# A change to a kernel

A Trainium2 kernel in Tile for eight cores. Each change is traced through the code before it is run; then its result is given, and at the end why.

## The reference

~~~python
import numpy as np
import jax
import jax.numpy as jnp
def _softmax(x, axis=-1):
    return jax.nn.softmax(x, axis=axis)
def _gelu(x):
    return jax.nn.gelu(x, approximate=True)
def _silu(x):
    return jax.nn.silu(x)
def _sigmoid(x):
    return jax.nn.sigmoid(x)
def _layernorm(x, axis=-1, eps=1e-05):
    m = jnp.mean(x, axis=axis, keepdims=True)
    v = jnp.var(x, axis=axis, keepdims=True)
    return (x - m) / jnp.sqrt(v + eps)
def _scatter_add(tgt, idx, src, axis=0):
    return tgt.at[idx].add(src)
def _segment_sum(src, seg, n):
    return jax.ops.segment_sum(src, seg, n)
kernel_name = 'mk_seq_postln_d1_jaxref_r8_3b742f'
def setup_float32(seed: int=0):
    np.random.seed(seed)
    _w = jnp.asarray
    def _L0_attn_setup():
        import jax, jax.numpy as jnp
        import numpy as np
        D_MODEL = 128
        N_HEADS = 16
        D_HEAD = D_MODEL // N_HEADS
        GN_EPS = 1e-05
        key = jax.random.key(0)
        ks = jax.random.split(key, 5)
        B, T = (2, 256)
        s = 1.0 / np.sqrt(D_MODEL)
        x = jax.random.normal(ks[0], (B, T, D_MODEL), dtype=jnp.float32)
        W_q = jax.random.normal(ks[1], (D_MODEL, D_MODEL), dtype=jnp.float32) * s
        W_k = jax.random.normal(ks[2], (D_MODEL, D_MODEL), dtype=jnp.float32) * s
        W_v = jax.random.normal(ks[3], (D_MODEL, D_MODEL), dtype=jnp.float32) * s
        W_o = jax.random.normal(ks[4], (D_MODEL, D_MODEL), dtype=jnp.float32) * s
        gn_weight = jnp.ones((D_MODEL,), dtype=jnp.float32)
        gn_bias = jnp.zeros((D_MODEL,), dtype=jnp.float32)
        return {'x': x, 'W_q': W_q, 'W_k': W_k, 'W_v': W_v, 'W_o': W_o, 'gn_weight': gn_weight, 'gn_bias': gn_bias}
    _L0_attn_in = _L0_attn_setup()
    def _L0_ffn_setup():
        import jax, jax.numpy as jnp
        import numpy as np
        TOP_K = 2
        NUM_EXPERTS = 8
        DIM = 128
        HIDDEN = 352
        BS, SLEN = (2, 128)
        def _grouped_ffn(x, w1, w2, w3, counts):
            num_experts = w1.shape[0]
            ends = jnp.cumsum(counts)
            starts = ends - counts
            t = jnp.arange(x.shape[0])
            out = jnp.zeros((x.shape[0], w2.shape[-1]), x.dtype)
            for e in range(num_experts):
                m = ((t >= starts[e]) & (t < ends[e])).astype(x.dtype)[:, None]
                xe = x * m
                h = jax.nn.silu(xe @ w1[e]) * (xe @ w3[e])
                out = out + h @ w2[e] * m
            return out
        key = jax.random.key(0)
        k = jax.random.split(key, 5)
        std = 0.02
        return {'x': jax.random.normal(k[0], (BS, SLEN, DIM), jnp.float32), 'gate_w': jax.random.normal(k[1], (NUM_EXPERTS, DIM), jnp.float32) * std, 'expert_bias': jnp.zeros((NUM_EXPERTS,), jnp.float32), 'w1': jax.random.normal(k[2], (NUM_EXPERTS, DIM, HIDDEN), jnp.float32) * std, 'w2': jax.random.normal(k[3], (NUM_EXPERTS, HIDDEN, DIM), jnp.float32) * std, 'w3': jax.random.normal(k[4], (NUM_EXPERTS, DIM, HIDDEN), jnp.float32) * std}
    _L0_ffn_in = _L0_ffn_setup()
    _d = {'L0_attn_x': _L0_attn_in['x'], 'L0_attn_W_q': _L0_attn_in['W_q'], 'L0_attn_W_k': _L0_attn_in['W_k'], 'L0_attn_W_v': _L0_attn_in['W_v'], 'L0_attn_W_o': _L0_attn_in['W_o'], 'L0_attn_gn_weight': _L0_attn_in['gn_weight'], 'L0_attn_gn_bias': _L0_attn_in['gn_bias'], 'L0_ffn_gate_w': _L0_ffn_in['gate_w'], 'L0_ffn_expert_bias': _L0_ffn_in['expert_bias'], 'L0_ffn_w1': _L0_ffn_in['w1'], 'L0_ffn_w2': _L0_ffn_in['w2'], 'L0_ffn_w3': _L0_ffn_in['w3']}
    _x0 = _d['L0_attn_x']
    _d['L0_attn_x'] = jax.random.normal(jax.random.fold_in(jax.random.key(0), 1), (2, 1024, 128), dtype=_x0.dtype)
    del _x0
    return _d
def reference_float32(L0_attn_x, L0_attn_W_q, L0_attn_W_k, L0_attn_W_v, L0_attn_W_o, L0_attn_gn_weight, L0_attn_gn_bias, L0_ffn_gate_w, L0_ffn_expert_bias, L0_ffn_w1, L0_ffn_w2, L0_ffn_w3):
    def _L0_attn_ref(x, W_q, W_k, W_v, W_o, gn_weight, gn_bias):
        import jax, jax.numpy as jnp
        import numpy as np
        D_MODEL = 128
        N_HEADS = 16
        D_HEAD = D_MODEL // N_HEADS
        GN_EPS = 1e-05
        B, T, _ = x.shape
        H, Dh = (N_HEADS, D_HEAD)
        q = (x @ W_q.T).reshape(B, T, H, Dh)
        k = (x @ W_k.T).reshape(B, T, H, Dh)
        v = (x @ W_v.T).reshape(B, T, H, Dh)
        gammas = jnp.asarray([1.0 - 2.0 ** (-5.0 - i) for i in range(H)], dtype=jnp.float32)
        idx = jnp.arange(T, dtype=jnp.float32)
        diff = idx[:, None] - idx[None, :]
        decay = jnp.where(diff >= 0, gammas[:, None, None] ** jnp.maximum(diff, 0.0), 0.0)
        scale = jnp.sqrt(jnp.asarray(Dh, dtype=x.dtype))
        qk = jnp.einsum('bthd,bshd->bhts', q, k)
        attn = qk * decay[None] / scale
        y = jnp.einsum('bhts,bshd->bthd', attn, v)
        yg = y.transpose(0, 2, 3, 1)
        mean = yg.mean(axis=(2, 3), keepdims=True)
        var = yg.var(axis=(2, 3), keepdims=True)
        yn = (yg - mean) / jnp.sqrt(var + GN_EPS)
        yn = yn * gn_weight.reshape(1, H, Dh, 1) + gn_bias.reshape(1, H, Dh, 1)
        y = yn.transpose(0, 3, 1, 2).reshape(B, T, H * Dh)
        return y @ W_o.T
    def _L0_ffn_ref(x, gate_w, expert_bias, w1, w2, w3):
        import jax, jax.numpy as jnp
        import numpy as np
        TOP_K = 2
        NUM_EXPERTS = 8
        DIM = 128
        HIDDEN = 352
        BS, SLEN = (2, 128)
        def _grouped_ffn(x, w1, w2, w3, counts):
            num_experts = w1.shape[0]
            ends = jnp.cumsum(counts)
            starts = ends - counts
            t = jnp.arange(x.shape[0])
            out = jnp.zeros((x.shape[0], w2.shape[-1]), x.dtype)
            for e in range(num_experts):
                m = ((t >= starts[e]) & (t < ends[e])).astype(x.dtype)[:, None]
                xe = x * m
                h = jax.nn.silu(xe @ w1[e]) * (xe @ w3[e])
                out = out + h @ w2[e] * m
            return out
        bs, slen, dim = x.shape
        num_experts = gate_w.shape[0]
        xf = x.reshape(bs * slen, dim)
        scores = jax.nn.softmax((xf @ gate_w.T).astype(jnp.float32), axis=-1)
        _, sel = jax.lax.top_k(scores + expert_bias, TOP_K)
        top_scores = jnp.take_along_axis(scores, sel, axis=1).reshape(-1)
        sel_flat = sel.reshape(-1)
        counts = jnp.zeros((num_experts,), jnp.int32).at[sel_flat].add(1)
        order = jnp.argsort(sel_flat, stable=True)
        top_scores_sorted = top_scores[order]
        token_idx = order // TOP_K
        routed = xf[token_idx] * top_scores_sorted[:, None].astype(xf.dtype)
        routed_out = _grouped_ffn(routed, w1, w2, w3, counts)
        out = jnp.zeros_like(xf).at[token_idx].add(routed_out)
        return out.reshape(bs, slen, dim)
    x = L0_attn_x
    x = _layernorm(x + _L0_attn_ref(x, L0_attn_W_q, L0_attn_W_k, L0_attn_W_v, L0_attn_W_o, L0_attn_gn_weight, L0_attn_gn_bias), axis=-1)
    x = _layernorm(x + _L0_ffn_ref(x, L0_ffn_gate_w, L0_ffn_expert_bias, L0_ffn_w1, L0_ffn_w2, L0_ffn_w3), axis=-1)
    return x
_drawn_inputs = setup_float32
def setup_float32(seed=0):
    import zlib
    import numpy as np
    out = dict(_drawn_inputs(seed))
    spreads = {'L0_attn_gn_weight': (1.0, 0.2),
     'L0_attn_gn_bias': (0.0, 0.1),
     'L0_ffn_expert_bias': (0.0, 0.8)}
    factors = {'L0_ffn_gate_w': 8.0, 'L0_ffn_w1': 8.0, 'L0_ffn_w2': 8.0, 'L0_ffn_w3': 8.0}
    for name, (base, spread) in spreads.items():
        noise = np.random.default_rng([zlib.crc32(name.encode()), seed]).standard_normal(out[name].shape)
        drawn = base * np.exp(spread * noise) if base else spread * noise
        out[name] = jnp.asarray(drawn.astype(out[name].dtype))
    for name, factor in factors.items():
        out[name] = (out[name] * factor).astype(out[name].dtype)
    return out
def setup_inputs():
    return {k: jnp.asarray(v).astype(jnp.bfloat16) for k, v in setup_float32(0).items()}
def reference(**inputs):
    out = reference_float32(**{k: v.astype(jnp.float32) for k, v in inputs.items()})
    return jax.tree.map(lambda v: v.astype(jnp.bfloat16), out)
~~~

## The kernel

This version passes the check below.

~~~python
import numpy as np
import ml_dtypes
import concourse.bass as bass
from concourse import mybir
BF = mybir.dt.bfloat16
F32 = mybir.dt.float32
ALU = mybir.AluOpType
ACTF = mybir.ActivationFunctionType
AX = mybir.AxisListType
H, DH, D, E, HID = 16, 8, 128, 8, 352
G8 = [list(range(8))]
def input_shard_spec():
    return {"L0_attn_x": ("core_a", ("core_b", "hbm"), None)}
def _pack(parts):
    cols, off, pos = [], {}, 0
    for name, a in parts:
        b = np.ascontiguousarray(a).view(np.uint16).reshape(128, -1)
        off[name] = (pos, b.shape[1], a.dtype == np.float32)
        pos += b.shape[1]
        cols.append(b)
    return np.ascontiguousarray(np.concatenate(cols, axis=1)).view(np.float32), off
def _consts():
    bf, f4 = ml_dtypes.bfloat16, np.float32
    gam = np.array([1.0 - 2.0 ** (-5.0 - i) for i in range(H)], dtype=np.float64)
    lg = np.log(gam)
    ch = np.arange(D)
    hh = ch // DH
    bm = (hh[:, None] == hh[None, :]).astype(np.float64)
    cm = np.eye(D) - 1.0 / D
    t = np.arange(256)
    dq = np.exp(lg[hh][:, None] * t[None, :])
    qm = ((ch[:, None] % 32) // 8 == np.arange(4)[None, :]).astype(np.float64)
    s = np.arange(128)
    dk = np.exp(-lg[None, None, :] * (s[:, None, None] + 128.0 * np.arange(2)[None, :, None]))
    wt = np.zeros((D, 8, 8))
    for p in range(8):
        for r in range(8):
            if r // 4 == p // 4 and r < p:
                wt[:, p, r] = np.exp(lg[hh] * 256.0 * (p - r))
    ss = np.arange(128) % 64
    cau = (np.arange(64)[None, :] >= ss[:, None]).astype(np.float64)
    t1 = _pack([("dk", dk.reshape(128, 32).astype(f4)), ("qm", qm.astype(f4)), ("dq", dq.astype(bf)), ("bm", bm.astype(bf))])
    t2 = _pack([("wt", wt.reshape(128, 64).astype(f4)), ("gm", (bm / 8192.0).astype(f4)), ("cau", cau.astype(bf)), ("cm", cm.astype(bf))])
    return t1, t2
def bc(ap, axis, n):
    a = ap.unsqueeze(axis)
    sh = list(a.shape)
    sh[axis] = n
    return a.to_broadcast(sh)
def kernel(tc, ins, outs):
    nc = tc.nc
    V, S, P, T, SP = nc.vector, nc.scalar, nc.gpsimd, nc.tensor, nc.sync
    ET = mybir.EngineType
    out = outs[0]
    (t1_np, o1), (t2_np, o2) = _consts()
    t1_d = nc.inline_tensor(t1_np, name="t1_tab")
    t2_d = nc.inline_tensor(t2_np, name="t2_tab")
    pidv = V.partition_id()
    x = ins["L0_attn_x"].rearrange("b t c -> (b t) c")
    with tc.sbuf_pool(name="sb", bufs=1) as sb, tc.psum_pool(name="ps", bufs=1) as ps:
        def st(shape, dt, name):
            return sb.tile(shape, dt, name=name)
        def bank(tag, name, shape=(128, 512), dt=F32):
            return ps.tile(list(shape), dt, name=name, tag=tag)
        ug = st([128, 8, 8], F32, "ug")
        stall = st([128, 8, 4], F32, "stall")
        ev = [st([128, 8, 128], BF, f"ev{i}") for i in range(2)]
        with tc.collective(replica_groups=G8, shared_outs=[ug[:], stall[:], ev[0][:], ev[1][:]], sems=4) as cc, \
                tc.manual_schedule(engines={ET.PE, ET.Activation, ET.DVE, ET.SP}):
            sems = cc.sems
            S.preload_act_table_set("natural_log_exp_and_others")
            xs0 = st([128, 2, 128], BF, "xs0")
            SP.dma_start(out=xs0[:], in_=x.rearrange("(i p) c -> p i c", p=128))
            wr = {k: st([128, 128], BF, "w" + k) for k in "qkvo"}
            t1 = st([128, t1_np.shape[1]], F32, "t1")
            t2 = st([128, t2_np.shape[1]], F32, "t2")
            def tab(tile, off, name):
                p, n, f = off[name]
                a = tile[:, p // 2:(p + n) // 2]
                return a if f else a.bitcast(BF)
            SP.dma_start(out=wr["k"][:], in_=ins["L0_attn_W_k"][:, :])
            SP.dma_start(out=wr["v"][:], in_=ins["L0_attn_W_v"][:, :])
            SP.dma_start(out=t1[:], in_=t1_d[:, :])
            SP.dma_start(out=wr["q"][:], in_=ins["L0_attn_W_q"][:, :])
            SP.dma_start(out=t2[:], in_=t2_d[:, :])
            SP.dma_start(out=wr["o"][:], in_=ins["L0_attn_W_o"][:, :])
            w1 = st([128, 8, HID], BF, "w1")
            w3 = st([128, 8, HID], BF, "w3")
            w2a = st([128, 8, 256], BF, "w2a")
            w2b = st([96, 8, 128], BF, "w2b")
            w1s, w3s, w2 = ins["L0_ffn_w1"].rearrange("e c h -> c e h"), ins["L0_ffn_w3"].rearrange("e c h -> c e h"), ins["L0_ffn_w2"]
            gw = st([8, 128], BF, "gw")
            gn = st([128, 2], BF, "gn")
            eb = st([128, 8], BF, "eb")
            SP.dma_start(out=gw[:], in_=ins["L0_ffn_gate_w"][:, :])
            SP.dma_start(out=gn[:, 0:1], in_=ins["L0_attn_gn_weight"][:].unsqueeze(1))
            SP.dma_start(out=gn[:, 1:2], in_=ins["L0_attn_gn_bias"][:].unsqueeze(1))
            SP.dma_start(out=eb[:], in_=ins["L0_ffn_expert_bias"][:].partition_broadcast(128))
            dk = tab(t1, o1, "dk").rearrange("p (c h) -> p c h", c=2)
            qm, dq, bm = (tab(t1, o1, n) for n in ("qm", "dq", "bm"))
            wtall, gmat, cau, cmat = (tab(t2, o2, n) for n in ("wt", "gm", "cau", "cm"))
            idt = st([128, 128], BF, "idt")
            ident = idt[:]
            P.memset(ident, 1.0)
            P.affine_select(out=ident, in_=ident, compare_op=ALU.is_equal, fill=0.0, base=0, pattern=[[-1, 128]], channel_multiplier=1)
            v4 = st([128, 2, 4, 4, 32], BF, "v4")
            V.memset(v4[:], 0.0)
            epsv = st([128, 2], F32, "epsv")
            V.memset(epsv[:, 0:1], 1e-5 * 1024)
            V.memset(epsv[:, 1:2], 0.0)
            epst = st([128, 1], F32, "epst")
            V.memset(epst[:], 1e-5)
            mh = st([128, 1], F32, "mh")
            V.memset(mh[:], -0.5)
            on = st([128, 128], BF, "on")
            V.memset(on[:], 1.0)
            tpx = bank("b0", "tpx", (128, 2, 128), BF)
            for i in range(2):
                T.transpose(tpx[:, i, :], xs0[:, i, :], ident)
            xT = st([128, 256], BF, "xT")
            V.tensor_copy(xT[:], tpx[:].rearrange("p i c -> p (i c)"))
            wT = st([128, 3, 128], BF, "wT")
            tpw = {}
            for j, k in enumerate("kvq"):
                tpw[k] = bank(f"b{[1, 2, 7][j]}", "tp" + k, (128, 128), BF)
                T.transpose(tpw[k][:], wr[k][:], ident)
                if k != "q":
                    S.activation(wT[:, j, :], tpw[k][:], ACTF.Copy)
            kv = [bank(f"b{3 + i}", f"kv{i}", (128, 256)) for i in range(2)]
            for i in range(2):
                T.matmul(kv[i][:], xT[:, 128 * i:128 * i + 128], wT[:, 0:2, :].rearrange("p a c -> p (a c)"), start=True, stop=True)
            kd = st([128, 2, 128], BF, "kd")
            vb = st([128, 2, 128], BF, "vb")
            for i in range(2):
                V.tensor_tensor(kd[:, i, :].rearrange("p (h d) -> p h d", h=H), kv[i][:, 0:128].rearrange("p (h d) -> p h d", h=H), bc(dk[:, i, :], 2, DH), ALU.mult)
                S.activation(vb[:, i, :], kv[i][:, 128:256], ACTF.Copy, scale=float(8.0 ** -0.5))
            S.activation(wT[:, 2, :], tpw["q"][:], ACTF.Copy)
            for j in range(4):
                P.tensor_copy(v4[:, :, :, j, 8 * j:8 * j + 8], vb[:].rearrange("p c (g r) -> p c g r", g=4)[:, :, :, 8 * j:8 * j + 8])
            up3 = bank("b7", "up3", (128, 128))
            T.matmul(up3[:], kd[:, 0, :], vb[:, 0, :], start=True, stop=False)
            T.matmul(up3[:], kd[:, 1, :], vb[:, 1, :], start=False, stop=True)
            qp = bank("b5", "qp", (128, 256))
            T.matmul(qp[:], wT[:, 2, :], xT[:], start=True, stop=True)
            tk = bank("b6", "tk", (128, 2, 128), BF)
            for i in range(2):
                T.transpose(tk[:, i, :], kd[:, i, :], ident)
            up = bank("b0", "up", (128, 3, 128))
            T.matmul(up[:, 1, :], kd[:, 0, :], vb[:, 0, :], start=True, stop=True)
            T.matmul(up[:, 2, :], kd[:, 0, :], vb[:, 0, :], start=True, stop=False)
            T.matmul(up[:, 2, :], kd[0:64, 1, :], vb[0:64, 1, :], start=False, stop=True)
            T.matmul(up[:, 0, :], kd[0:64, 0, :], vb[0:64, 0, :], start=True, stop=True)
            um = st([128, 128], F32, "um")
            V.tensor_tensor(um[:], up3[:], bm, ALU.mult)
            uc = st([128, 8], F32, "uc")
            V.tensor_reduce(uc[:], um[:].rearrange("p (h d) -> p d h", h=H), AX.X, ALU.add)
            n0 = cc.remote_dma_broadcast_einops(ug[:], uc[:], remote_sem=sems[0], repeat="R p f -> S p R f")
            qd = st([128, 256], BF, "qd")
            V.tensor_tensor(qd[:], qp[:], dq, ALU.mult)
            kT = st([128, 256], BF, "kT")
            S.activation(kT[:], tk[:].rearrange("p i c -> p (i c)"), ACTF.Copy)
            qe = st([128, 4, 256], BF, "qe")
            for j in (0, 1, 2):
                V.tensor_scalar(qe[:, j, :], qd[:], qm[:, j:j + 1], None, op0=ALU.mult)
            S.activation(qe[:, 3, :], qd[:], ACTF.Copy, scale=qm[:, 3:4])
            S.dma_start(out=w1[:, 0:4, :], in_=w1s[:, 0:4, :])
            S.dma_start(out=w3[:, 0:4, :], in_=w3s[:, 0:4, :])
            pg = [bank(f"b{1 + g}", f"pg{g}", (128, 2, 4, 64)) for g in range(4)]
            pb = [st([128, 2, 4, 64], BF, f"pb{g}") for g in range(4)]
            pr = [st([128, 2, 4, 64], BF, f"pr{g}") for g in range(2)]
            for c in range(2):
                for g in range(4):
                    for hf in range(2):
                        o = 128 * c + 64 * hf
                        T.matmul(pg[g][64 * hf:64 * hf + 64, c], kT[32 * g:32 * g + 32, o:o + 64], qe[32 * g:32 * g + 32, :, o:o + 64],
                                 start=True, stop=True, tile_position=(32 * g, 64 * hf))
            cs = st([128, 3, 128], BF, "cs")
            V.tensor_tensor(cs[:], up[:], bc(bm, 1, 3), ALU.mult)
            def pmask(g, src):
                V.tensor_tensor(pb[g][:].rearrange("p c j t -> p (c j) t"), src, bc(cau, 1, 8), ALU.mult)
            for g in (2, 3):
                S.activation(pr[g - 2][:], pg[g][:], ACTF.Copy)
            pmask(0, pg[0][:].rearrange("p c j t -> p (c j) t"))
            pmask(2, pr[0][:].rearrange("p c j t -> p (c j) t"))
            pmask(1, pg[1][:].rearrange("p c j t -> p (c j) t"))
            pmask(3, pr[1][:].rearrange("p c j t -> p (c j) t"))
            y = [bank(f"b{5 + hf}", f"y{hf}", (128, 2, 64)) for hf in range(2)]
            qdv = qd[:].rearrange("p (c f t) -> p c f t", c=2, f=2)
            def ymm(gs):
                for c in range(2):
                    for j in range(4):
                        for g in gs:
                            for hf in range(2):
                                T.matmul(y[hf][32 * g:32 * g + 32, c, :], v4[64 * hf:64 * hf + 64, c, g, j, :], pb[g][64 * hf:64 * hf + 64, c, j, :],
                                         start=(c == 0 and j == 0), stop=False, skip_group_check=True, tile_position=(64 * hf, 32 * g))
            ymm((0, 2))
            ymm((1, 3))
            T.matmul(y[1][:, 0, :], cs[:, 0, :], qdv[:, 0, 1, :], start=False, stop=False, skip_group_check=True)
            T.matmul(y[0][:, 1, :], cs[:, 1, :], qdv[:, 1, 0, :], start=False, stop=False, skip_group_check=True)
            T.matmul(y[1][:, 1, :], cs[:, 2, :], qdv[:, 1, 1, :], start=False, stop=False, skip_group_check=True)
            cc.wait_inc(sems[0], n0, acquire=[ug[:]])
            sw = st([128, 8, 8], F32, "sw")
            V.tensor_tensor(sw[:], ug[:], bc(wtall[:, bass.ds(pidv * 8, 8)], 2, 8), ALU.mult)
            s0 = st([128, 8], F32, "s0")
            V.tensor_reduce(s0[:], sw[:].rearrange("p r d -> p d r"), AX.X, ALU.add)
            sbk = st([128, 16, 8], BF, "sbk")
            V.tensor_tensor(sbk[:], bm.rearrange("p (h d) -> p h d", h=H), bc(s0[:], 1, H), ALU.mult)
            for hf in range(2):
                T.matmul(y[hf][:], sbk[:].rearrange("p h d -> p (h d)"), qdv[:, :, hf, :], start=False, stop=True, skip_group_check=True)
            sg = st([128, 4], F32, "sg")
            ysb = st([128, 2, 2, 64], BF, "ysb")
            jk = st([128, 2, 64], BF, "jk")
            for hf in range(2):
                S.activation(jk[:], y[hf][:], ACTF.Square, accum_out=sg[:, hf:hf + 1])
            for hf in (1, 0):
                V.tensor_scalar(ysb[:, :, hf, :], y[hf][:], 1.0, None, op0=ALU.mult, op1=ALU.add, accum_out=sg[:, 2 + hf:3 + hf])
            n1 = cc.remote_dma_broadcast_einops(stall[:], sg[:], remote_sem=sems[1], repeat="R p f -> S p R f")
            rx = st([128, 144], BF, "rx")
            P.tensor_copy(rx[:, 0:128], cmat)
            gT = st([128, 8], BF, "gT")
            gtp = bank("b0", "gtp", (128, 8), BF)
            T.transpose(gtp[:], gw[:], ident[0:8, 0:8])
            S.activation(gT[:], gtp[:], ACTF.Copy)
            cgp = bank("b7", "cgp", (128, 8))
            T.matmul(cgp[:], cmat, gT[:], start=True, stop=True)
            S.activation(rx[:, 128:136], cgp[:], ACTF.Copy)
            V.tensor_tensor(rx[:, 136:144], cgp[:], rx[:, 128:136], ALU.subtract)
            wo = bank("b0", "wo", (128, 136))
            T.matmul(wo[:, 128:136], wr["o"][:], rx[:, 136:144], start=True, stop=False, skip_group_check=True)
            T.matmul(wo[:], wr["o"][:], rx[:, 0:136], start=False, stop=True, skip_group_check=True)
            woc = st([128, 144], BF, "woc")
            wog = st([128, 144], BF, "wog")
            S.activation(woc[:, 0:136], wo[:], ACTF.Copy)
            V.tensor_tensor(woc[:, 136:144], wo[:, 128:136], woc[:, 128:136], ALU.subtract)
            V.tensor_scalar(wog[:, 0:136], wo[:], gn[:, 0:1], None, op0=ALU.mult)
            V.scalar_tensor_tensor(wog[:, 136:144], wo[:, 128:136], gn[:, 0:1], wog[:, 128:136], op0=ALU.mult, op1=ALU.subtract)
            gnb = st([128, 128], BF, "gnb")
            V.tensor_scalar(gnb[:], on[:], gn[:, 1:2], None, op0=ALU.mult)
            R = [bank(f"b{1 + i}", f"R{i}", (128, 136)) for i in range(2)]
            def racc(i, lhs, rhs, first=False, last=False):
                T.matmul(R[i][:, 128:136], lhs, rhs[:, 136:144], start=first, stop=False, skip_group_check=True)
                T.matmul(R[i][:], lhs, rhs[:, 0:136], start=False, stop=last, skip_group_check=True)
            for i in range(2):
                racc(i, xT[:, 128 * i:128 * i + 128], rx, first=True)
                racc(i, gnb[:], woc)
            mv = bank("b3", "mv", (128, 2))
            T.matmul(mv[:], gmat, epsv[:], start=True, stop=False)
            S.dma_start(out=w1[:, 4:8, :], in_=w1s[:, 4:8, :])
            S.dma_start(out=w3[:, 4:8, :], in_=w3s[:, 4:8, :])
            S.dma_start(out=w2a[:], in_=w2[:, 0:256, :].rearrange("e (p k) d -> p e (k d)", k=2))
            S.dma_start(out=w2b[:], in_=w2[:, 256:352, :].rearrange("e p d -> p e d"))
            cc.wait_inc(sems[1], n1, acquire=[stall[:]])
            red = st([128, 2], F32, "red")
            V.tensor_reduce(red[:], stall[:, bass.ds((pidv // 4) * 4, 4), :].rearrange("p r (f a) -> p f r a", f=2), AX.XY, ALU.add)
            T.matmul(mv[:], gmat, red[:], start=False, stop=True)
            nv = st([128, 1], F32, "nv")
            V.tensor_scalar(nv[:], mv[:, 1:2], mv[:, 1:2], mv[:, 0:1], op0=ALU.mult, op1=ALU.subtract)
            lv = st([128, 1], F32, "lv")
            rs_ = st([128, 1], F32, "rs_")
            S.activation(lv[:], nv[:], ACTF.Ln, scale=-1.0)
            S.activation(rs_[:], lv[:], ACTF.Exp, scale=-0.5)
            yn = st([128, 256], BF, "yn")
            V.tensor_scalar(yn[:], ysb[:].rearrange("p c f t -> p (c f t)"), mv[:, 1:2], rs_[:], op0=ALU.subtract, op1=ALU.mult)
            for i in range(2):
                racc(i, yn[:, 128 * i:128 * i + 128], wog, last=True)
            warm = bank("b7", "warm", (128, 512))
            def heat(n):
                for _ in range(n):
                    T.matmul(warm[:, 0:128], idt[:], on[:], start=True, stop=True, skip_group_check=True)
            heat(12)
            ssq = st([128, 2], F32, "ssq")
            jk2 = st([128, 128], BF, "jk2")
            rsb = st([128, 2, 128], BF, "rsb")
            mx = st([128, 2], F32, "mx")
            le = st([128, 2, 8], F32, "le")
            ex = st([128, 2, 8], F32, "ex")
            den = st([128, 2], F32, "den")
            for i in range(2):
                S.activation(jk2[:], R[i][:, 0:128], ACTF.Square, scale=float(128.0 ** -0.5), accum_out=ssq[:, i:i + 1])
            for i in (1, 0):
                V.tensor_reduce(mx[:, i:i + 1], R[i][:, 128:136], AX.X, ALU.max)
                V.tensor_scalar(le[:, i, :], R[i][:, 128:136], mx[:, i:i + 1], None, op0=ALU.subtract)
                V.tensor_copy(rsb[:, i, :], R[i][:, 0:128])
            lss = st([128, 2], F32, "lss")
            rstd = st([128, 2], F32, "rstd")
            S.activation(lss[:], ssq[:], ACTF.Ln, bias=epst[:])
            S.activation(rstd[:], lss[:], ACTF.Exp, scale=-0.5)
            for i in range(2):
                S.activation(ex[:, i, :], le[:, i, :], ACTF.Exp, scale=rstd[:, i:i + 1], accum_out=den[:, i:i + 1])
            S.preload_act_table(ACTF.Silu)
            bi = st([128, 2, 8], F32, "bi")
            m8 = st([128, 2, 8], F32, "m8")
            sx = st([128, 2, 8], F32, "sx")
            fac = st([128, 2], F32, "fac")
            xn = st([128, 2, 128], BF, "xn")
            x2 = st([128, 2, 128], BF, "x2")
            dg = st([128, 2, 8, 128], BF, "dg")
            xe = st([128, 2, 8, 128], BF, "xe")
            def route(i):
                P.tensor_scalar(x2[:, i, :], rsb[:, i, :], rstd[:, i:i + 1], None, op0=ALU.mult)
                V.reciprocal(fac[:, i:i + 1], den[:, i:i + 1])
                P.tensor_scalar(xn[:, i, :], x2[:, i, :], fac[:, i:i + 1], None, op0=ALU.mult)
                V.scalar_tensor_tensor(bi[:, i, :], eb[:], den[:, i:i + 1], ex[:, i, :], op0=ALU.mult, op1=ALU.add)
                V.max(m8[:, i, :], bi[:, i, :])
                V.scalar_tensor_tensor(sx[:, i, :], bi[:, i, :], m8[:, i, 1:2], ex[:, i, :], op0=ALU.is_ge, op1=ALU.mult)
            def diag(eng, i, e):
                eng.tensor_scalar(dg[:, i, e, :], ident, sx[:, i, e:e + 1], None, op0=ALU.mult)
            def expand(i, pr_, tag):
                xp = bank(tag, "xp", (128, 2, 128))
                T.matmul(xp[:], xn[:, i, :], dg[:, i, 2 * pr_:2 * pr_ + 2, :], start=True, stop=True)
                S.activation(xe[:, i, 2 * pr_:2 * pr_ + 2, :], xp[:], ACTF.Copy)
            route(0)
            for e in range(8):
                diag(V, 0, e)
            for p_ in range(4):
                expand(0, p_, f"b{3 + p_}")
            route(1)
            for e in range(8):
                diag(P, 1, e)
            O = [bank("b7", "O0", (128, 128)), bank("b0", "O1", (128, 128))]
            nblk = 0
            pend = None
            def drain(p):
                i, blk, w, hh, last = p
                for m, (e, k) in enumerate(blk):
                    wd = w2b[:, e, :] if k == 2 else w2a[:, e, 128 * k:128 * k + 128]
                    T.matmul(O[i][:], hh[0:w, m, :], wd, start=False, stop=(last and m == len(blk) - 1))
            def finish_tile(i):
                b6 = st([128, 6], F32, f"b6_{i}")
                b2 = st([128, 2], F32, f"b2_{i}")
                r2 = st([128, 2], F32, f"r2_{i}")
                V.bn_stats(b6[:], O[i][:])
                V.bn_aggr(b2[:], b6[:])
                if i == 0:
                    V.tensor_scalar(r2[:, 0:1], b2[:, 1:2], 1e-5, None, op0=ALU.add)
                    P.tensor_tensor(r2[:, 1:2], r2[:, 0:1], mh[:], ALU.pow)
                else:
                    S.activation(r2[:, 1:2], b2[:, 1:2], ACTF.Abs_reciprocal_sqrt, bias=epst[:])
                fo = st([128, 128], BF, f"fo{i}")
                V.tensor_scalar(fo[:], O[i][:], b2[:, 0:1], r2[:, 1:2], op0=ALU.subtract, op1=ALU.mult)
                n = cc.remote_dma_broadcast_einops(ev[i][:], fo[:], remote_sem=sems[2 + i], repeat="R p f -> S p R f")
                cc.wait_inc(sems[2 + i], n, acquire=[ev[i][:]])
                SP.dma_start(out=out.rearrange("b t c -> (b t) c").rearrange("(r i p) c -> i p r c", r=8, i=2, p=128)[i], in_=ev[i][:])
            for i in range(2):
                T.matmul(O[i][:], ident, x2[:, i, :], start=True, stop=False)
                for q in range(2):
                    blocks = [[(4 * q + a, k) for a in (0, 1) for k in (0, 1)], [(4 * q + a, k) for a in (2, 3) for k in (0, 1)], [(4 * q + a, 2) for a in range(4)]]
                    for bi_, blk in enumerate(blocks):
                        w = 96 if blk[0][1] == 2 else 128
                        par = nblk % 3
                        gp = bank(f"b{1 + 2 * par}", "gp", (128, 4, 128))
                        upp = bank(f"b{2 + 2 * par}", "upp", (128, 4, 128))
                        for dst, wgt in ((gp, w1), (upp, w3)):
                            for m, (e, k) in enumerate(blk):
                                ws = wgt[:, e, 256:352] if k == 2 else wgt[:, e, k:256:2]
                                T.matmul(dst[0:w, m, :], ws, xe[:, i, e, :], start=True, stop=True)
                        sg_ = sb.tile([128, 4, 128], BF, name="sg_", tag="sg_", bufs=3)
                        hh = sb.tile([128, 4, 128], BF, name="hh", tag="hh", bufs=3)
                        last = q == 1 and bi_ == 2
                        hs = [(0, 2), (2, 4)] if (i == 1 and last) else [(0, 4)]
                        for a, b in hs:
                            S.activation(sg_[0:w, a:b], gp[0:w, a:b], ACTF.Silu)
                            V.tensor_tensor(hh[0:w, a:b], upp[0:w, a:b], sg_[0:w, a:b], ALU.mult)
                        if pend is not None:
                            drain(pend)
                            if pend[4]:
                                finish_tile(pend[0])
                        pend = (i, blk, w, hh, last)
                        nblk += 1
                        if i == 0 and nblk in (3, 4, 5, 6):
                            expand(1, nblk - 3, "b0")
            S.preload_act_table(ACTF.Abs_reciprocal_sqrt)
            drain(pend)
            finish_tile(1)
~~~

## The check

Each version is built for the chip and then run in the instruction-level simulator with its race detector on. The run must end, and the outputs must be finite and agree with the reference within bounds. A version can fail by a data race, a semaphore race, a deadlock, NaN or inf, wrong values, a read of memory that it has not written, or a refusal by the build. The simulator fills memory that was never written with NaN and refuses most reads of bytes that still belong to an earlier tile. Tile gives a tile its slot at its first write; tiles of one tag take their slots in the order in which the code first writes them, while other ready work may be reordered; a deadlock over slots is found when the kernel is built. The race detector takes semaphore waits and drains, with what follows from them, as order. Queue order serves between TensorE's matmuls and transposes, except in the row-tile case below; on another engine it does not order a compute instruction's write after an earlier compute instruction's read, whatever the distance. It also counts as data races, when nothing orders them, two engines on one PSUM bank and 32-partition quadrant, reads included; two matmuls from different row tiles of one tiling mode into one bank and quadrant; and two Pool instructions in which different Q7 cores both read or both write the same 16 partitions, the cores being counted from each operand's start partition. A wait on an engine's compute instruction covers its earlier compute instructions. Most reads of SBUF or PSUM bytes last written under another tensor's name are refused, padding included.

## Change 1, to the kernel above

~~~diff
--- before.py
+++ after.py
@@ -119,30 +119,35 @@
                 T.transpose(tpx[:, i, :], xs0[:, i, :], ident)
             xT = st([128, 256], BF, "xT")
             V.tensor_copy(xT[:], tpx[:].rearrange("p i c -> p (i c)"))
-            wT = st([128, 3, 128], BF, "wT")
-            tpw = {}
-            for j, k in enumerate("kvq"):
-                tpw[k] = bank(f"b{[1, 2, 7][j]}", "tp" + k, (128, 128), BF)
-                T.transpose(tpw[k][:], wr[k][:], ident)
-                if k != "q":
-                    S.activation(wT[:, j, :], tpw[k][:], ACTF.Copy)
-            kv = [bank(f"b{3 + i}", f"kv{i}", (128, 256)) for i in range(2)]
-            for i in range(2):
-                T.matmul(kv[i][:], xT[:, 128 * i:128 * i + 128], wT[:, 0:2, :].rearrange("p a c -> p (a c)"), start=True, stop=True)
+            wT = {k: st([128, 128], BF, "wT" + k) for k in "kvq"}
+            def wtrans(k, tag):
+                tpw = bank(tag, "tp" + k, (128, 128), BF)
+                T.transpose(tpw[:], wr[k][:], ident)
+                return tpw
+            tpk = wtrans("k", "b1")
+            S.activation(wT["k"][:], tpk[:], ACTF.Copy)
+            tpv = wtrans("v", "b2")
+            S.activation(wT["v"][:], tpv[:], ACTF.Copy)
+            Kp = bank("b1", "Kp", (128, 2, 128))
+            Vp = bank("b2", "Vp", (128, 2, 128))
+            for dst, k in ((Kp, "k"), (Vp, "v")):
+                for i in range(2):
+                    T.matmul(dst[:, i, :], xT[:, 128 * i:128 * i + 128], wT[k][:], start=True, stop=True)
+            tpq = wtrans("q", "b6")
             kd = st([128, 2, 128], BF, "kd")
             vb = st([128, 2, 128], BF, "vb")
-            for i in range(2):
-                V.tensor_tensor(kd[:, i, :].rearrange("p (h d) -> p h d", h=H), kv[i][:, 0:128].rearrange("p (h d) -> p h d", h=H), bc(dk[:, i, :], 2, DH), ALU.mult)
-                S.activation(vb[:, i, :], kv[i][:, 128:256], ACTF.Copy, scale=float(8.0 ** -0.5))
-            S.activation(wT[:, 2, :], tpw["q"][:], ACTF.Copy)
+            V.tensor_tensor(kd[:].rearrange("p c (h d) -> p (c h) d", h=H), Kp[:].rearrange("p c (h d) -> p (c h) d", h=H),
+                            bc(dk.rearrange("p c h -> p (c h)"), 2, DH), ALU.mult)
+            S.activation(vb[:], Vp[:], ACTF.Copy, scale=float(8.0 ** -0.5))
+            S.activation(wT["q"][:], tpq[:], ACTF.Copy)
             for j in range(4):
                 P.tensor_copy(v4[:, :, :, j, 8 * j:8 * j + 8], vb[:].rearrange("p c (g r) -> p c g r", g=4)[:, :, :, 8 * j:8 * j + 8])
             up3 = bank("b7", "up3", (128, 128))
             T.matmul(up3[:], kd[:, 0, :], vb[:, 0, :], start=True, stop=False)
             T.matmul(up3[:], kd[:, 1, :], vb[:, 1, :], start=False, stop=True)
             qp = bank("b5", "qp", (128, 256))
-            T.matmul(qp[:], wT[:, 2, :], xT[:], start=True, stop=True)
-            tk = bank("b6", "tk", (128, 2, 128), BF)
+            T.matmul(qp[:], wT["q"][:], xT[:], start=True, stop=True)
+            tk = bank("b3", "tk", (128, 2, 128), BF)
             for i in range(2):
                 T.transpose(tk[:, i, :], kd[:, i, :], ident)
             up = bank("b0", "up", (128, 3, 128))
@@ -150,6 +155,9 @@
             T.matmul(up[:, 2, :], kd[:, 0, :], vb[:, 0, :], start=True, stop=False)
             T.matmul(up[:, 2, :], kd[0:64, 1, :], vb[0:64, 1, :], start=False, stop=True)
             T.matmul(up[:, 0, :], kd[0:64, 0, :], vb[0:64, 0, :], start=True, stop=True)
+            gT = st([128, 8], BF, "gT")
+            gtp = bank("b6", "gtp", (128, 8), BF)
+            T.transpose(gtp[:], gw[:], ident[0:8, 0:8])
             um = st([128, 128], F32, "um")
             V.tensor_tensor(um[:], up3[:], bm, ALU.mult)
             uc = st([128, 8], F32, "uc")
@@ -159,10 +167,15 @@
             V.tensor_tensor(qd[:], qp[:], dq, ALU.mult)
             kT = st([128, 256], BF, "kT")
             S.activation(kT[:], tk[:].rearrange("p i c -> p (i c)"), ACTF.Copy)
+            S.activation(gT[:], gtp[:], ACTF.Copy)
             qe = st([128, 4, 256], BF, "qe")
             for j in (0, 1, 2):
                 V.tensor_scalar(qe[:, j, :], qd[:], qm[:, j:j + 1], None, op0=ALU.mult)
             S.activation(qe[:, 3, :], qd[:], ACTF.Copy, scale=qm[:, 3:4])
+            upr = st([128, 3, 128], BF, "upr")
+            cs = st([128, 3, 128], BF, "cs")
+            S.activation(upr[:], up[:], ACTF.Copy)
+            P.tensor_tensor(cs[:], upr[:], bc(bm, 1, 3), ALU.mult)
             S.dma_start(out=w1[:, 0:4, :], in_=w1s[:, 0:4, :])
             S.dma_start(out=w3[:, 0:4, :], in_=w3s[:, 0:4, :])
             pg = [bank(f"b{1 + g}", f"pg{g}", (128, 2, 4, 64)) for g in range(4)]
@@ -174,16 +187,27 @@
                         o = 128 * c + 64 * hf
                         T.matmul(pg[g][64 * hf:64 * hf + 64, c], kT[32 * g:32 * g + 32, o:o + 64], qe[32 * g:32 * g + 32, :, o:o + 64],
                                  start=True, stop=True, tile_position=(32 * g, 64 * hf))
-            cs = st([128, 3, 128], BF, "cs")
-            V.tensor_tensor(cs[:], up[:], bc(bm, 1, 3), ALU.mult)
-            def pmask(g, src):
-                V.tensor_tensor(pb[g][:].rearrange("p c j t -> p (c j) t"), src, bc(cau, 1, 8), ALU.mult)
+            def pmask(g, src, eng=V):
+                eng.tensor_tensor(pb[g][:].rearrange("p c j t -> p (c j) t"), src[:].rearrange("p c j t -> p (c j) t"), bc(cau, 1, 8), ALU.mult)
             for g in (2, 3):
                 S.activation(pr[g - 2][:], pg[g][:], ACTF.Copy)
-            pmask(0, pg[0][:].rearrange("p c j t -> p (c j) t"))
-            pmask(2, pr[0][:].rearrange("p c j t -> p (c j) t"))
-            pmask(1, pg[1][:].rearrange("p c j t -> p (c j) t"))
-            pmask(3, pr[1][:].rearrange("p c j t -> p (c j) t"))
+            rx = st([128, 144], BF, "rx")
+            P.tensor_copy(rx[:, 0:128], cmat)
+            cgp = bank("b7", "cgp", (128, 8))
+            T.matmul(cgp[:], cmat, gT[:], start=True, stop=True)
+            S.activation(rx[:, 128:136], cgp[:], ACTF.Copy)
+            pmask(0, pg[0])
+            pmask(2, pr[0])
+            V.tensor_tensor(rx[:, 136:144], cgp[:], rx[:, 128:136], ALU.subtract)
+            cc.wait_inc(sems[0], n0, acquire=[ug[:]])
+            sw = st([128, 8, 8], F32, "sw")
+            V.tensor_tensor(sw[:], ug[:], bc(wtall[:, bass.ds(pidv * 8, 8)], 2, 8), ALU.mult)
+            s0 = st([128, 8], F32, "s0")
+            V.tensor_reduce(s0[:], sw[:].rearrange("p r d -> p d r"), AX.X, ALU.add)
+            sbk = st([128, 16, 8], BF, "sbk")
+            V.tensor_tensor(sbk[:], bm.rearrange("p (h d) -> p h d", h=H), bc(s0[:], 1, H), ALU.mult)
+            pmask(1, pg[1])
+            pmask(3, pr[1])
             y = [bank(f"b{5 + hf}", f"y{hf}", (128, 2, 64)) for hf in range(2)]
             qdv = qd[:].rearrange("p (c f t) -> p c f t", c=2, f=2)
             def ymm(gs):
@@ -194,48 +218,32 @@
                                 T.matmul(y[hf][32 * g:32 * g + 32, c, :], v4[64 * hf:64 * hf + 64, c, g, j, :], pb[g][64 * hf:64 * hf + 64, c, j, :],
                                          start=(c == 0 and j == 0), stop=False, skip_group_check=True, tile_position=(64 * hf, 32 * g))
             ymm((0, 2))
+            wo = bank("b0", "wo", (128, 136))
+            T.matmul(wo[:, 128:136], wr["o"][:], rx[:, 136:144], start=True, stop=False, skip_group_check=True)
+            T.matmul(wo[:], wr["o"][:], rx[:, 0:136], start=False, stop=True, skip_group_check=True)
             ymm((1, 3))
-            T.matmul(y[1][:, 0, :], cs[:, 0, :], qdv[:, 0, 1, :], start=False, stop=False, skip_group_check=True)
-            T.matmul(y[0][:, 1, :], cs[:, 1, :], qdv[:, 1, 0, :], start=False, stop=False, skip_group_check=True)
-            T.matmul(y[1][:, 1, :], cs[:, 2, :], qdv[:, 1, 1, :], start=False, stop=False, skip_group_check=True)
-            cc.wait_inc(sems[0], n0, acquire=[ug[:]])
-            sw = st([128, 8, 8], F32, "sw")
-            V.tensor_tensor(sw[:], ug[:], bc(wtall[:, bass.ds(pidv * 8, 8)], 2, 8), ALU.mult)
-            s0 = st([128, 8], F32, "s0")
-            V.tensor_reduce(s0[:], sw[:].rearrange("p r d -> p d r"), AX.X, ALU.add)
-            sbk = st([128, 16, 8], BF, "sbk")
-            V.tensor_tensor(sbk[:], bm.rearrange("p (h d) -> p h d", h=H), bc(s0[:], 1, H), ALU.mult)
             for hf in range(2):
-                T.matmul(y[hf][:], sbk[:].rearrange("p h d -> p (h d)"), qdv[:, :, hf, :], start=False, stop=True, skip_group_check=True)
+                T.matmul(y[hf][:], sbk[:].rearrange("p h d -> p (h d)"), qdv[:, :, hf, :], start=False, stop=False, skip_group_check=True)
+            T.matmul(y[0][:, 1, :], cs[:, 1, :], qdv[:, 1, 0, :], start=False, stop=True, skip_group_check=True)
+            T.matmul(y[1][:, 0, :], cs[:, 0, :], qdv[:, 0, 1, :], start=False, stop=True, skip_group_check=True)
+            T.matmul(y[1][:, 1, :], cs[:, 2, :], qdv[:, 1, 1, :], start=False, stop=True, skip_group_check=True)
             sg = st([128, 4], F32, "sg")
             ysb = st([128, 2, 2, 64], BF, "ysb")
             jk = st([128, 2, 64], BF, "jk")
             for hf in range(2):
                 S.activation(jk[:], y[hf][:], ACTF.Square, accum_out=sg[:, hf:hf + 1])
-            for hf in (1, 0):
-                V.tensor_scalar(ysb[:, :, hf, :], y[hf][:], 1.0, None, op0=ALU.mult, op1=ALU.add, accum_out=sg[:, 2 + hf:3 + hf])
+                V.tensor_scalar(ysb[:, :, 1 - hf, :], y[1 - hf][:], 1.0, None, op0=ALU.mult, op1=ALU.add, accum_out=sg[:, 3 - hf:4 - hf])
             n1 = cc.remote_dma_broadcast_einops(stall[:], sg[:], remote_sem=sems[1], repeat="R p f -> S p R f")
-            rx = st([128, 144], BF, "rx")
-            P.tensor_copy(rx[:, 0:128], cmat)
-            gT = st([128, 8], BF, "gT")
-            gtp = bank("b0", "gtp", (128, 8), BF)
-            T.transpose(gtp[:], gw[:], ident[0:8, 0:8])
-            S.activation(gT[:], gtp[:], ACTF.Copy)
-            cgp = bank("b7", "cgp", (128, 8))
-            T.matmul(cgp[:], cmat, gT[:], start=True, stop=True)
-            S.activation(rx[:, 128:136], cgp[:], ACTF.Copy)
-            V.tensor_tensor(rx[:, 136:144], cgp[:], rx[:, 128:136], ALU.subtract)
-            wo = bank("b0", "wo", (128, 136))
-            T.matmul(wo[:, 128:136], wr["o"][:], rx[:, 136:144], start=True, stop=False, skip_group_check=True)
-            T.matmul(wo[:], wr["o"][:], rx[:, 0:136], start=False, stop=True, skip_group_check=True)
             woc = st([128, 144], BF, "woc")
             wog = st([128, 144], BF, "wog")
             S.activation(woc[:, 0:136], wo[:], ACTF.Copy)
+            V.tensor_scalar(wog[:, 0:136], wo[:], gn[:, 0:1], None, op0=ALU.mult)
             V.tensor_tensor(woc[:, 136:144], wo[:, 128:136], woc[:, 128:136], ALU.subtract)
-            V.tensor_scalar(wog[:, 0:136], wo[:], gn[:, 0:1], None, op0=ALU.mult)
             V.scalar_tensor_tensor(wog[:, 136:144], wo[:, 128:136], gn[:, 0:1], wog[:, 128:136], op0=ALU.mult, op1=ALU.subtract)
             gnb = st([128, 128], BF, "gnb")
             V.tensor_scalar(gnb[:], on[:], gn[:, 1:2], None, op0=ALU.mult)
+            mv = bank("b3", "mv", (128, 2))
+            T.matmul(mv[:], gmat, epsv[:], start=True, stop=False)
             R = [bank(f"b{1 + i}", f"R{i}", (128, 136)) for i in range(2)]
             def racc(i, lhs, rhs, first=False, last=False):
                 T.matmul(R[i][:, 128:136], lhs, rhs[:, 136:144], start=first, stop=False, skip_group_check=True)
@@ -243,8 +251,6 @@
             for i in range(2):
                 racc(i, xT[:, 128 * i:128 * i + 128], rx, first=True)
                 racc(i, gnb[:], woc)
-            mv = bank("b3", "mv", (128, 2))
-            T.matmul(mv[:], gmat, epsv[:], start=True, stop=False)
             S.dma_start(out=w1[:, 4:8, :], in_=w1s[:, 4:8, :])
             S.dma_start(out=w3[:, 4:8, :], in_=w3s[:, 4:8, :])
             S.dma_start(out=w2a[:], in_=w2[:, 0:256, :].rearrange("e (p k) d -> p e (k d)", k=2))
@@ -267,20 +273,21 @@
             def heat(n):
                 for _ in range(n):
                     T.matmul(warm[:, 0:128], idt[:], on[:], start=True, stop=True, skip_group_check=True)
-            heat(12)
+            heat(24)
             ssq = st([128, 2], F32, "ssq")
             jk2 = st([128, 128], BF, "jk2")
-            rsb = st([128, 2, 128], BF, "rsb")
+            jk3 = st([128, 128], BF, "jk3")
+            rsf = st([128, 2, 136], F32, "rsf")
             mx = st([128, 2], F32, "mx")
             le = st([128, 2, 8], F32, "le")
             ex = st([128, 2, 8], F32, "ex")
             den = st([128, 2], F32, "den")
-            for i in range(2):
-                S.activation(jk2[:], R[i][:, 0:128], ACTF.Square, scale=float(128.0 ** -0.5), accum_out=ssq[:, i:i + 1])
-            for i in (1, 0):
-                V.tensor_reduce(mx[:, i:i + 1], R[i][:, 128:136], AX.X, ALU.max)
-                V.tensor_scalar(le[:, i, :], R[i][:, 128:136], mx[:, i:i + 1], None, op0=ALU.subtract)
-                V.tensor_copy(rsb[:, i, :], R[i][:, 0:128])
+            S.activation(jk2[:], R[0][:, 0:128], ACTF.Square, scale=float(128.0 ** -0.5), accum_out=ssq[:, 0:1])
+            V.tensor_copy(rsf[:, 1, :], R[1][:])
+            V.scalar_tensor_tensor(jk3[:], rsf[:, 1, 0:128], 1.0 / 128.0, rsf[:, 1, 0:128], op0=ALU.mult, op1=ALU.mult, accum_out=ssq[:, 1:2])
+            V.tensor_copy(rsf[:, 0, :], R[0][:])
+            V.tensor_reduce(mx[:], rsf[:, :, 128:136], AX.X, ALU.max)
+            V.tensor_tensor(le[:], rsf[:, :, 128:136], bc(mx[:], 2, 8), ALU.subtract)
             lss = st([128, 2], F32, "lss")
             rstd = st([128, 2], F32, "rstd")
             S.activation(lss[:], ssq[:], ACTF.Ln, bias=epst[:])
@@ -291,41 +298,45 @@
             bi = st([128, 2, 8], F32, "bi")
             m8 = st([128, 2, 8], F32, "m8")
             sx = st([128, 2, 8], F32, "sx")
+            cf = st([128, 2, 8], BF, "cf")
             fac = st([128, 2], F32, "fac")
-            xn = st([128, 2, 128], BF, "xn")
             x2 = st([128, 2, 128], BF, "x2")
             dg = st([128, 2, 8, 128], BF, "dg")
             xe = st([128, 2, 8, 128], BF, "xe")
+            for i in range(2):
+                V.tensor_scalar(x2[:, i, :], rsf[:, i, 0:128], rstd[:, i:i + 1], None, op0=ALU.mult)
             def route(i):
-                P.tensor_scalar(x2[:, i, :], rsb[:, i, :], rstd[:, i:i + 1], None, op0=ALU.mult)
+                V.scalar_tensor_tensor(bi[:, i, :], eb[:], den[:, i:i + 1], ex[:, i, :], op0=ALU.mult, op1=ALU.add)
                 V.reciprocal(fac[:, i:i + 1], den[:, i:i + 1])
-                P.tensor_scalar(xn[:, i, :], x2[:, i, :], fac[:, i:i + 1], None, op0=ALU.mult)
-                V.scalar_tensor_tensor(bi[:, i, :], eb[:], den[:, i:i + 1], ex[:, i, :], op0=ALU.mult, op1=ALU.add)
                 V.max(m8[:, i, :], bi[:, i, :])
                 V.scalar_tensor_tensor(sx[:, i, :], bi[:, i, :], m8[:, i, 1:2], ex[:, i, :], op0=ALU.is_ge, op1=ALU.mult)
-            def diag(eng, i, e):
-                eng.tensor_scalar(dg[:, i, e, :], ident, sx[:, i, e:e + 1], None, op0=ALU.mult)
+                V.tensor_scalar(cf[:, i, :], sx[:, i, :], fac[:, i:i + 1], None, op0=ALU.mult)
+            def diag(i, a, b):
+                V.tensor_tensor(dg[:, i, a:b, :], bc(ident, 1, b - a), bc(cf[:, i, a:b], 2, 128), ALU.mult)
             def expand(i, pr_, tag):
                 xp = bank(tag, "xp", (128, 2, 128))
-                T.matmul(xp[:], xn[:, i, :], dg[:, i, 2 * pr_:2 * pr_ + 2, :], start=True, stop=True)
+                T.matmul(xp[:], x2[:, i, :], dg[:, i, 2 * pr_:2 * pr_ + 2, :], start=True, stop=True)
                 S.activation(xe[:, i, 2 * pr_:2 * pr_ + 2, :], xp[:], ACTF.Copy)
             route(0)
-            for e in range(8):
-                diag(V, 0, e)
             for p_ in range(4):
+                diag(0, 2 * p_, 2 * p_ + 2)
                 expand(0, p_, f"b{3 + p_}")
             route(1)
-            for e in range(8):
-                diag(P, 1, e)
+            diag(1, 0, 4)
+            diag(1, 4, 8)
             O = [bank("b7", "O0", (128, 128)), bank("b0", "O1", (128, 128))]
             nblk = 0
-            pend = None
+            pend = []
+            later = []
             def drain(p):
                 i, blk, w, hh, last = p
                 for m, (e, k) in enumerate(blk):
                     wd = w2b[:, e, :] if k == 2 else w2a[:, e, 128 * k:128 * k + 128]
                     T.matmul(O[i][:], hh[0:w, m, :], wd, start=False, stop=(last and m == len(blk) - 1))
-            def finish_tile(i):
+                if last:
+                    stats2(i)
+            ln2 = {}
+            def stats2(i):
                 b6 = st([128, 6], F32, f"b6_{i}")
                 b2 = st([128, 2], F32, f"b2_{i}")
                 r2 = st([128, 2], F32, f"r2_{i}")
@@ -336,6 +347,9 @@
                     P.tensor_tensor(r2[:, 1:2], r2[:, 0:1], mh[:], ALU.pow)
                 else:
                     S.activation(r2[:, 1:2], b2[:, 1:2], ACTF.Abs_reciprocal_sqrt, bias=epst[:])
+                ln2[i] = (b2, r2)
+            def send(i):
+                b2, r2 = ln2[i]
                 fo = st([128, 128], BF, f"fo{i}")
                 V.tensor_scalar(fo[:], O[i][:], b2[:, 0:1], r2[:, 1:2], op0=ALU.subtract, op1=ALU.mult)
                 n = cc.remote_dma_broadcast_einops(ev[i][:], fo[:], remote_sem=sems[2 + i], repeat="R p f -> S p R f")
@@ -355,20 +369,21 @@
                                 ws = wgt[:, e, 256:352] if k == 2 else wgt[:, e, k:256:2]
                                 T.matmul(dst[0:w, m, :], ws, xe[:, i, e, :], start=True, stop=True)
                         sg_ = sb.tile([128, 4, 128], BF, name="sg_", tag="sg_", bufs=3)
-                        hh = sb.tile([128, 4, 128], BF, name="hh", tag="hh", bufs=3)
+                        hh = sb.tile([128, 4, 128], BF, name="hh", tag="hh", bufs=4)
                         last = q == 1 and bi_ == 2
                         hs = [(0, 2), (2, 4)] if (i == 1 and last) else [(0, 4)]
                         for a, b in hs:
                             S.activation(sg_[0:w, a:b], gp[0:w, a:b], ACTF.Silu)
                             V.tensor_tensor(hh[0:w, a:b], upp[0:w, a:b], sg_[0:w, a:b], ALU.mult)
-                        if pend is not None:
-                            drain(pend)
-                            if pend[4]:
-                                finish_tile(pend[0])
-                        pend = (i, blk, w, hh, last)
+                        pend.append((i, blk, w, hh, last))
                         nblk += 1
-                        if i == 0 and nblk in (3, 4, 5, 6):
-                            expand(1, nblk - 3, "b0")
+                        if i == 0 and nblk in (1, 2, 3, 4):
+                            expand(1, nblk - 1, "b0")
+                        if nblk == 10:
+                            send(0)
+                        if len(pend) > 2:
+                            drain(pend.pop(0))
             S.preload_act_table(ACTF.Abs_reciprocal_sqrt)
-            drain(pend)
-            finish_tile(1)
+            while pend:
+                drain(pend.pop(0))
+            send(1)
~~~

### Trace

1. Hunks in order.
 - Projection: `wT` split into `wTk/wTv/wTq`; `kv0/kv1` (b3, b4) become `Kp` (b1), `Vp` (b2); `tpq` moves b7 to b6; `tk` moves b6 to b3.
 - `gtp` moves b0 to b6, and `gT` moves earlier.
 - `cs` is made by ScalarE (`upr`) and Pool.
 - `rx`, `cgp`, the `sems[0]` wait, `sw`, `s0`, `sbk` move before `pmask(1)`.
 - `wo` goes between the two `ymm` calls; the `cs` matmuls go after `sbk`, with new stop flags.
 - `ysb` interleaved with `jk`; `wog` swapped with a `woc` piece; `mv` before `R`; `heat(24)`.
 - `rsb` becomes fp32 `rsf`; a `scalar_tensor_tensor` with `accum_out` makes `ssq[:, 1:2]`.
 - `xn` is replaced by `cf`; `dg` is built by broadcast `tensor_tensor`.
 - `pend` becomes a list of depth two, `hh` gets 4 buffers, `finish_tile` splits into `stats2` and `send`.

2. Projection slots. b1 runs tpk, Kp, pg0, R0, gp; b2 runs tpv, Vp, pg1, R1, upp. `Kp` needs `tpk` released by the copy into `wT["k"]`. TensorE order is tpk, tpv, Kp twice, Vp twice, tpq; ScalarE order is wTk, wTv, vb, wTq. No ScalarE entry waits on a TensorE entry that stands behind its own consumer, so there is no cycle. `Kp[:, 1, :]` with `start=True` clears the bits of the bank holding `Kp[:, 0, :]`: is that half lost? The Trainium skill's PSUM page says only bits are cleared, not data, and neither half accumulates further. Both survive.

3. Shapes of `kd`. `Kp` viewed as (c h) d is [128, 32, 8]; `dk` flattened is [128, 32], broadcast to [128, 32, 8] in the same c, h order. One PSUM input, one SBUF input, all from partition 0. Legal and equal to the old product.

4. b3, b6, b7, b0 chains.
 - b3: tk, pg2, mv, xp, gp. pg2 waits for the `kT` copy, issued before `qe[:, 3]`, which pg needs anyway.
 - b6: tpq, gtp, y1, xp, upp. `gtp` waits for the `wTq` copy; y1 waits for the `gT` copy, ahead of the pr copies.
 - b7: up3, cgp, warm, O0. `cgp` waits for `um` on VectorE, already behind it.
 - b0: tpx, up, wo, four xp, O1. `wo` waits for `upr`.
 Each release stands earlier in program order than the write that needs it.

5. `cs`. ScalarE reads `up` from PSUM into SBUF `upr`; Pool multiplies `upr` by `bm`, both SBUF, so GpSimd never meets PSUM. `bm` is 0 or 1, so rounding before the mask gives the same bf16. All Pool operands start at partition 0, so each core keeps its own 16 partitions.

6. Moved wait: can VectorE block on `sems[0]` while some peer's send depends on work behind that wait? The send of `uc` follows `um` and the reduce, both far ahead on VectorE. `wo`, placed before `ymm((1, 3))` on TensorE, needs `rx[:, 136:144]`, whose subtract is ahead of the wait. `ymm((0, 2))` needs pmask 0 and 2, also ahead. Only `ymm((1, 3))` and `sbk` sit behind it. No core's send depends on a later instruction. The acquire of `ug` still precedes `sw`.

7. Accumulation in y. For every g, c=0, j=0 starts and clears its bank and quadrant; c=1 finds clear bits and overwrites, and later j add. `ymm` covers all four g before `sbk` adds over the whole tile, then `cs[1]` adds to y0 chunk 1, `cs[0]` and `cs[2]` to y1. The sum is only reordered. `wo` in between uses b0. In the `ymm` calls row tile 0 writes b5 and row tile 64 writes b6, never one bank. Does y0 chunk 0 lack a stop? Yes: its last writer is `sbk` with `stop=False`. The skill says `last_mm` has no observable effect and allows a synchronised read mid-group; every writer of y carries `skip_group_check=True`. The printed lines give no refusal there.

8. Statistics. hf=0: ScalarE reads y0 and VectorE reads y1 into `sg[:, 3:4]`; hf=1: ScalarE reads y1 and VectorE reads y0 into `sg[:, 2:3]`. Column 2+hf is preserved. The same-bank pairs are tracked by Tile: ScalarE y0 before VectorE y0, VectorE y1 before ScalarE y1; this is acyclic with the queue orders. `woc[:, 128:136]` and `wog[:, 128:136]` are both written before the instructions that subtract them.

9. LayerNorm 1. `R[1]` is copied whole, 136 columns fp32, into `rsf[:, 1]`; `R[0]` is copied after ScalarE's square of it, ordered by bank. `rsf` is fully written before the reduce over [128, 2, 8] to [128, 2], and `le` broadcasts `mx` along axis 2. The accumulating `scalar_tensor_tensor` gives x·(1/128)·x; does `accum_out` sum, with `op1` being mult? In `tensor_scalar` here `op1=ALU.add` follows a multiply by 1.0 and names the reduction; in this instruction op1 joins the second tensor. The Trainium skill does not say which reduction applies; a sum is the natural meaning, matching ScalarE's mean square. This stays the one semantic unknown.

10. Routing. `cf = sx * fac` in bf16; `dg[s, e, t] = ident[s, t] * cf[s, e]`; `expand` yields x2[s, c]·cf[s, e]. Formerly 1/den sat in `xn` and `sx` was rounded in `dg`; the product is the same to one bf16 rounding. `x2` for both tiles is written before `route`. `diag(0, 2p, 2p+2)` precedes each `expand(0, p)`; both `diag(1, ...)` precede the block loop.

11. Pipeline by hand. After nblk=1, pend is [0]; 2: [0, 1]; 3: drain 0. Middle: nblk=8 drains block 5, whose `last` is true (q=1, bi_=2), so `stats2(0)` fills `ln2[0]`. nblk=10: `send(0)` finds it. nblk=12 drains 9; the tail drains 10 and 11, then `stats2(1)` and `send(1)`. Live `hh`: block n needs the slot of n-4, drained at the end of iteration n-2, so four slots suffice. `sg_` is consumed in its own iteration. `expand(1, 0..3)` run at nblk 1 to 4, before `O[1]` takes b0 at block 6 and before any xe of tile 1 is read. O0 stays in b7 until `send(0)`.

12. Does splitting `send(0)` from its statistics expose anything? `r2` from Pool's pow is tracked; `fo0` reads O0 after all of its drains; `sems[2]` and `sems[3]` keep one broadcast each. `later` is unused. SBUF growth is a few KiB per partition.

13. Weighing: every slot chain releases in program order, and no new operand is illegal by partition or memory. The riskiest new access is the VectorE `accum_out` feeding `ssq[:, 1:2]`, followed by y0 chunk 0 read without a stop; the latter closes on `skip_group_check=True` and the skill's rule on `last_mm`. For the former, `ssq` is written before `lss`, leaving only the reduction's meaning. The forecast is a pass, with wrong values or a build refusal as the residue.

Verdict before the run: it passes the check (chance of passing: 82 in 100).

### Result

The version passed the check.

## Why change 1 passed

A near version gave wrong values:

~~~text
AssertionError: relative error 6.890582e-01 > 2e-2
assert 0.6890582469260754 < 0.02
~~~

From that version to this one:

~~~diff
--- before.py
+++ after.py
@@ -138,5 +138,5 @@
             vb = st([128, 2, 128], BF, "vb")
             V.tensor_tensor(kd[:].rearrange("p c (h d) -> p (c h) d", h=H), Kp[:].rearrange("p c (h d) -> p (c h) d", h=H),
-                            bc(dk, 2, DH), ALU.mult)
+                            bc(dk.rearrange("p c h -> p (c h)"), 2, DH), ALU.mult)
             S.activation(vb[:], Vp[:], ACTF.Copy, scale=float(8.0 ** -0.5))
             S.activation(wT["q"][:], tpq[:], ACTF.Copy)
~~~

The likeliest place to break is the fused decay multiply for `kd`. Its output is viewed as `"p c (h d) -> p (c h) d"`, shape [128, 32, 8], so the factor must be repeated along the last axis, once per `d`. The passing line flattens first: `bc(dk.rearrange("p c h -> p (c h)"), 2, DH)` unsqueezes [128, 32] at axis 2 and gives [128, 32, 8], so channel 8h+d in chunk c gets `dk[c, h]`.

The near version passes `dk` itself, shape [128, 2, 16]. Axis 2 then falls between c and h, and `bc` gives [128, 2, 8, 16]. Both shapes hold 256 elements per partition, and the run reached the comparison, so the build did not refuse the mismatch. Paired in flat order (likely; the message shows no pairing), channel 8h+d gets head (8h+d) mod 16: channel 8 takes head 8's decay instead of head 1's. Only 8 of 128 channels keep their own factor. Everything built from `kd` (the scores, `up`, and the state that is sent) is finite but wrong, which fits `relative error 6.890582e-01 > 2e-2`.

The deciding rule comes from the code: `bc` inserts its axis at a position in the operand's own rank. The other reorderings keep every producer ahead of its reader.

The trace in hindsight. The forecast was right. Step 3 decided it: it worked out `dk` flattened to [128, 32], broadcast to [128, 32, 8], in the same c, h order as `kd`; the near version lacks exactly that flattening. Step 6 is right in its conclusion but loose in two sentences. `cc.wait_inc` holds no engine by itself: VectorE stops at `sw`, the first reader of `ug`. More than `ymm((1, 3))` and `sbk` stands behind that point, the send of `sg` included; what rules out a deadlock is that the count on `sems[0]` comes from the sends of `uc` alone, which are all ahead of it. Recounted: block n reuses the `hh` slot of block n-4, and with `nblk` 8 block 5 is drained, so `ln2[0]` exists before `send(0)` at 10.

Step 9 rested on a guess, that `accum_out` of the `scalar_tensor_tensor` sums; the pass supports it in the simulator. Step 7's missing stop on y0 chunk 0 is likewise accepted by the build and the simulator. Neither is shown on a chip: not run.

To carry over. When per-chunk elementwise calls are fused into one over a merged view, write out the broadcast operand's shape axis by axis, since an equal element count can build and still pair the wrong elements.
